# A change to a kernel

A Trainium2 kernel in raw Bass. Each change is traced through the code before it is run; then its result is given, and at the end why.

## The inputs

From the reference program:

~~~python
kernel_name = 'mk_xattn_ffn_d2_seqx_r8_d050d2'
~~~

The reference program's inputs, by name, type and shape:

~~~text
x: float32 [16, 128, 128]
ctx_1024: float32 [16, 128, 128]
fside_BxSx4_0: float32 [16, 128, 4]
L0_xattn_Wq: float32 [1024, 128]
L0_xattn_bq: float32 [1024]
L0_xattn_Wk: float32 [1024, 128]
L0_xattn_bk: float32 [1024]
L0_xattn_Wv: float32 [1024, 128]
L0_xattn_bv: float32 [1024]
L0_xattn_Wo: float32 [128, 1024]
L0_xattn_bo: float32 [128]
L0_xattn_Wg: float32 [16, 8]
L0_xattn_bg: float32 [16]
L0_ffn_w1: float32 [512, 128]
L0_ffn_b1: float32 [512]
L0_ffn_w2: float32 [128, 512]
L0_ffn_b2: float32 [128]
L1_xattn_igate_kernel: float32 [384, 8]
L1_xattn_igate_bias: float32 [8]
L1_xattn_fgate_kernel: float32 [384, 8]
L1_xattn_fgate_bias: float32 [8]
L1_ffn_router_w: float32 [128, 16]
L1_ffn_gate_w: float32 [16, 128, 64]
L1_ffn_up_w: float32 [16, 128, 64]
L1_ffn_down_w: float32 [16, 64, 128]
L1_ffn_shared_gate_w: float32 [128, 128]
L1_ffn_shared_up_w: float32 [128, 128]
L1_ffn_shared_down_w: float32 [128, 128]
~~~

## The kernel

This version passes the check below. Parts that the changes do not touch are left out, as marked.

~~~python
from contextlib import ExitStack
import math
import concourse.bass as bass
from concourse import mybir
F32 = mybir.dt.float32
BF16 = mybir.dt.bfloat16
F16 = mybir.dt.float16
ALU = mybir.AluOpType
ACT = mybir.ActivationFunctionType
AX = mybir.AxisListType
P = 128
B = 16
H0 = 16
DK = 64
HD = H0 * DK
CH = HD // P
# ... lines 17 to 23 stand in the diff
FC = F1 // P
H1 = 8
HW1 = P // H1
# ... lines 27 to 40 left out
G_UP = 4096.0
EXP_LN = "natural_log_exp_and_others"
NSPLIT = 3
def after(eng, sem, value):
    if isinstance(value, int) and value <= 0:
        return
    eng.wait_ge(sem, value)
class Order:
# ... lines 49 to 53 left out
    def add(self, ins):
        self.n += 1
        ins.then_inc(self.sem, 1)
# ... lines 57 to 64 left out
    for half in range(2):
# ... lines 66 to 72 left out
def build(nc, T, out, stage):
    ctx = ExitStack()
    with ctx:
        def sb(name, shape, dt=F32, where=ctx):
            return where.enter_context(nc.sbuf_tensor(name, shape, dt))
        x_sb = sb("x_sb", [P, B, P])
        ctx_sb = sb("ctx_sb", [P, B, P])
        ctxT2 = sb("ctxT2", [P, 2, B, P], F16)
        ident = sb("ident", [P, P])
# ... lines 82 to 85 left out
        steps = dict(dve=Order(ctx.enter_context(nc.semaphore("dve_order"))),
                     pool=Order(ctx.enter_context(nc.semaphore("pool_order"))),
                     asked=ctx.enter_context(nc.semaphore("sqrt_asked")),
                     shift=sb("ln_shift", [P, B]),
# ... lines 90 to 145 left out
        else:
            s_out = ctx.enter_context(nc.semaphore("s_out"))
            with nc.Block() as block:
                @block.sync
                def _(sp):
                    sp.dma_start(out.rearrange("b s d -> s b d"), x_sb[:]).then_inc(s_out, 16)
                    sp.wait_ge(s_out, 16)
def attention_phases(nc, T, sb, scope, x_sb, ctx_sb, ctxT2, ident, identb, bnst, mv, rstd, later, steps):
    buf = dict(
        xT2=sb("xT2", [P, 2, B, P], F16, scope),
        wT2=sb("wT2", [P, 3, 2, CH, P], F16, scope),
        woT=sb("woT", [P, CH, P], F32, scope),
        kron2=sb("kron2", [P, 2, H0, GN], F16, scope),
        spin=sb("spin", [P, B, P], F16, scope),
        spun=sb("spun", [P, 2, H0, P], F16, scope),
        biasT=sb("biasT", [P, 3 * CH], F32, scope),
# ... lines 162 to 170 left out
        emb2=sb("emb2", [P, 2, 2, NG, P], F16, scope),
# ... lines 172 to 177 left out
def prepare_phase(nc, T, sb, scope, x_sb, ctx_sb, ctxT2, ident, identb, bnst, mv, rstd, steps,
# ... lines 179 to 186 left out
    place = sb("place", [P, B, 4], F32, scope)
    area = sb("area", [P, B, 2], F32, scope)
    repeat = sb("repeat", [P, NG, P], F32, scope)
    kinds = sb("kinds", [P, B, P], F32, scope)
    kind2 = sb("kind2", [P, 2], F32, scope)
    delta32 = sb("delta32", [P, GN], F32, scope)
    shift = sb("shift", [P, 1], F32, scope)
# ... lines 194 to 209 left out
    angle = sb("angle", [P, 2 * P], F32, scope)
    turned = sb("turned", [P, 2 * P], F32, scope)
    rounds = sb("rounds", [P, 2 * P], F32, scope)
# ... lines 213 to 219 stand in the diff
    mix_hi = sb("mix_hi", [P, H0, TERMS], F16, scope)
    mix2 = sb("mix2", [P, H0, TERMS], F16, scope)
    mixer = sb("mixer", [P, H0, HALF, TERMS], F16, scope)
    spun_hi = sb("spun_hi", [P, 4, 4 * P], F16, scope)
# ... lines 224 to 234 left out
    boxes_ready, repeat_ready, kinds_ready, beta_psum, beta_ready, picked_psum, picked_read, sizes_ready = (
        sem(n) for n in ("boxes_ready", "repeat_ready", "kinds_ready", "beta_psum", "beta_ready", "picked_psum", "picked_read", "sizes_ready"))
# ... lines 237 to 253 left out
        k, half = divmod(n - 4, 2) if n < 8 else (2, n - 12)
        return wT2[:, k, 0, 4 * half:4 * half + 4], wT2[:, k, 1, 4 * half:4 * half + 4], W_UP
    def flat(a):
        return a.rearrange("p g m -> p (g m)")
    picks = psA[:, 0:2].rearrange("p a (x t) -> p (a x) t", t=2)
    mix_psum = psA[:, 2, 0:2 * H0].rearrange("p (a h) -> p a h", a=2)
# ... lines 260 to 268 stand in the diff
        @block.sync
        def _(sp):
            sp.dma_start(box[:], T["fside_BxSx4_0"].rearrange("b s c -> s b c")).then_inc(box_in, 16)
            sp.dma_start(x_sb[:], T["x"].rearrange("b s d -> s b d")).then_inc(x_in, 16)
# ... lines 273 to 277 left out
        def _(act):
            act.dma_start(wgh[:, 0:8], T["L0_xattn_Wg"]).then_inc(wgh_in, 16)
            with nc.allow_non_contiguous_dma(reason="16 words of bg, once"):
                act.dma_start(wgh[:, 8:9], T["L0_xattn_bg"].rearrange("(h o) -> h o", o=1)).then_inc(wgh_in, 16)
            nc.scalar.preload_act_table(ACT.Ln)
            act.wait_ge(boxes_ready, 1)
            nc.scalar.copy(half_of_kinds(0), columns_of_places()).then_inc(kinds_ready, 1)
            def beta_out(t):
                act.wait_ge(beta_psum, t + 1)
                nc.scalar.copy(beta[:, 4 * t:4 * t + 4], psB[:, t]).then_inc(beta_ready, 1)
# ... lines 288 to 295 left out
            nc.scalar.activation(wgp[:], wgp_psum, ACT.Copy, scale=G_UP).then_inc(wgp_ready, 1)
# ... lines 297 to 337 left out
            nc.scalar.copy(spin_hi[:], angle[:]).then_inc(spin_hi_ready, 1)
            nc.scalar.preload_act_table(ACT.Exp)
            act.wait_ge(wave_ready, 1)
            nc.scalar.copy(emb2[:, 0, 0], wave[:, 0]).then_inc(emb_hi, 1)
# ... lines 342 to 348 left out
        def _(pool):
# ... lines 350 to 363 left out
            pool.dma_start(bo_in[:], T["L0_xattn_bo"].rearrange("(o n) -> o n", o=1)
                           .to_broadcast([P, P])).then_inc(bias_in, 16)
# ... lines 366 to 376 left out
            for t in range(4):
                b = 4 * t + 2
                g.tensor_scalar(xn[:, b], x_sb[:, b], mv[:, b, 0:1], rstd[:, b:b + 1],
                                ALU.subtract, ALU.mult).then_inc(xn_pool, 1)
# ... lines 381 to 392 left out
        def _(dve):
            order = steps["dve"].on(dve)
            v = nc.vector
            dve.wait_ge(ident_ready, 2)
# ... lines 397 to 405 stand in the diff
            order.sync()
            order.add(v.tensor_scalar(place[:, :, 0:2], place[:, :, 0:2], 0.5, None, ALU.mult))
            order.add(v.tensor_scalar(place[:, :, 2:4], place[:, :, 2:4], 1.0, None, ALU.add))
# ... lines 409 to 428 left out
            for a, kind in enumerate((6, 2)):
                order.add(v.tensor_copy(wide[:, a, 0:12].rearrange("h (n t d) -> h n t d", n=NSPLIT, d=2),
                                        wgh[:, kind:kind + 2].unsqueeze(1).unsqueeze(3)
# ... lines 432 to 444 stand in the diff
            order.add(v.tensor_scalar(shift[:], shift[:], COS_SHIFT - 1.0, 1.0, ALU.mult, ALU.add))
            order.then(v.tensor_reduce(own[:].rearrange("p g b u -> p (g b u)"), picked[:], AX.X, ALU.add))
            order.add(v.tensor_copy(alpha[:, 0:B], own[:, :, :, 0].rearrange("p g b -> p b g")))
            order.add(v.tensor_scalar(least2[:], shift[:], 1e-3, None, ALU.mult))
# ... lines 449 to 483 left out
            def low_half(n):
                dve.wait_ge(hi_ready, n + 1)
                hi, lo, up = halves(n)
                v.scalar_tensor_tensor(out=lo, in0=psT[:, n % 3], scalar=up, in1=hi, op0=ALU.mult,
                                       op1=ALU.subtract).then_inc(lo_ready, 1)
# ... lines 489 to 496 left out
            v.scalar_tensor_tensor(out=flat(mix2[:]), in0=flat(mix_hi[:]), scalar=less_mix[:, 0:1],
                                   in1=flat(mix[:, 0]), op0=ALU.mult, op1=ALU.add).then_inc(mix2_ready, 1)
# ... lines 499 to 506 left out
            v.scalar_tensor_tensor(out=rounds[:], in0=rounds[:], scalar=ROUND, in1=turned[:], op0=ALU.subtract,
                                   op1=ALU.subtract).then_inc(rounds_ready, 1)
# ... lines 509 to 513 left out
            v.scalar_tensor_tensor(out=flat(whole[:].rearrange("p b g m -> p (b g) m")),
                                   in0=flat(whole[:].rearrange("p b g m -> p (b g) m")), scalar=ROUND,
                                   in1=flat(turns[:].rearrange("p b g m -> p (b g) m")), op0=ALU.subtract,
                                   op1=ALU.subtract).then_inc(frac_ready, 1)
            for t in range(4):
                for b in range(4 * t, 4 * t + XN_DVE):
                    v.tensor_scalar(xn[:, b], x_sb[:, b], mv[:, b, 0:1], rstd[:, b:b + 1],
                                    ALU.subtract, ALU.mult).then_inc(xn_dve, 1)
# ... lines 522 to 529 left out
            v.tensor_scalar(biasT[:], psA[:, 3, 0:3 * CH], W_UP, None, ALU.mult).then_inc(biasT_ready, 1)
# ... lines 531 to 540 left out
                                       op1=ALU.add).then_inc(spun_ready, 1)
        @block.tensor
# ... lines 543 to 549 stand in the diff
                                      repeat[:, g], place[:],
                                      start=(g == 0), stop=(g == NG - 1), skip_group_check=True)
# ... lines 552 to 559 left out
            for j in range(2):
                mm = nc.tensor.transpose(psT[:, 2, j], sizes[:, HALF * j:HALF * j + HALF]
                                         .rearrange("p q c -> p (q c)"), ident[:])
            mm.then_inc(sizes_psum, 1)
            pe.wait_ge(wider_ready, 1)
# ... lines 565 to 571 stand in the diff
            def turn(n, blocks):
                if n >= 3:
# ... lines 574 to 591 left out
            nc.tensor.transpose(psA[:, 3, 0:3 * CH], biases[:], ident[0:3 * CH, 0:3 * CH]).then_inc(bias_psum, 1)
# ... lines 593 to 626 left out
def attention_loop(nc, T, sb, scope, x_sb, ctxT2, identb, ident, bnst, mv, later, steps,
                   xT2, wT2, woT, kron2, spin, spun, biasT, bo_row, beta, alpha, gamma, least2,
                   arg, turns, whole, wave, emb2, vx2):
    def sem(name):
        return scope.enter_context(nc.semaphore(name))
# ... lines 632 to 649 stand in the diff
    max_psum, negmax_ready, score_psum, prob_ready, geo_psum, gprob_ready, gphi_ready, gplo_ready = (
        sem(n) for n in ("max_psum", "negmax_ready", "score_psum", "prob_ready", "geo_psum", "gprob_ready",
                         "gphi_ready", "gplo_ready"))
    pv_psum, rsum_ready, att_ready, attT_psum, attT_ready, op_psum, x1_ready, stat_ready = (
        sem(n) for n in ("pv_psum", "rsum_ready", "att_ready", "attT_psum", "attT_ready", "op_psum",
# ... lines 655 to 662 left out
    def heads(u):
        first = 2 * HG * (u // 2) + u % 2
# ... lines 665 to 670 stand in the diff
        return a.rearrange("p g m -> p (g m)")
    def pair_flat(a):
        return a.rearrange("p b g m -> p (b g m)")
    with nc.Block() as block:
# ... lines 675 to 691 left out
        def _(pool):
# ... lines 693 to 695 left out
            def low_emb(g, par):
                pool.wait_ge(emb_hi, g)
                gated()
                nc.gpsimd.tensor_tensor(emb2[:, par, 1], wave[:, par], emb2[:, par, 0],
                                        ALU.subtract).then_inc(emb_lo_odd if par else emb_lo_even, 2)
# ... lines 701 to 708 stand in the diff
                                        ALU.add).then_inc(x_biased, 1)
            def slots(b, par, half):
# ... lines 711 to 720 left out
        def _(pe):
            mm_ = nc.tensor.matmul
            def upper(a):
                return a.bitcast(BF16).rearrange("p (n two) -> p n two", two=2)[:, :, 1]
            def rows_of(h):
                return slice(DK * (h % 2), DK * (h % 2) + DK)
            def transposed_proj(k, src, b, half, into, done):
# ... lines 728 to 734 stand in the diff
            def q_proj(b, half, into):
                transposed_proj(0, xT2, b, half, into, qp_psum)
            def k_proj(b, half, into):
# ... lines 738 to 751 stand in the diff
            def scores(par, pair):
                for j in range(HG):
                    for odd in range(2):
                        h = heads(2 * pair + odd)[j]
                        mm_(psS[odd][:, j], kT[rows_of(h), par, h // 2], qT[rows_of(h), par, h // 2],
                            start=(j == 0), stop=False, skip_group_check=True)
                for odd in range(2):
                    for j in range(HG):
# ... lines 760 to 802 stand in the diff
                nxt = 1 - par
                pe.wait_ge(negmax_ready, UN * b + 2)
                after(pe, prob_ready, UN * b)
                pe.wait_ge(k_ready, 2 * b + 2)
                pe.wait_ge(q_ready, 2 * b + 2)
                scores(par, 0)
                maxima(par, 1)
                after(pe, emb_lo_odd if par else emb_lo_even, b + 1 if par else b)
                after(pe, gprob_ready, UN * b)
                geometry(b, par, half, 0)
# ... lines 813 to 897 stand in the diff
            def logs(g, par):
                act.wait_ge(clip_ready, g - 1)
# ... lines 900 to 904 left out
            def waves(g, par):
                act.wait_ge(frac_ready, g - 1)
                after(act, emb_lo_odd if par else emb_lo_even, g - 1 if par else g - 2)
                nc.scalar.activation(wave[:, par], whole[:, par], ACT.Sin, scale=-TURN).then_inc(wave_ready, 1)
            def high_emb(g, par):
# ... lines 910 to 921 stand in the diff
                exponentials(b, 0)
                exponentials(b, 1)
# ... lines 924 to 927 left out
                v_hi(b, par, 1)
                if par == 1 and made(b + 1):
# ... lines 930 to 939 stand in the diff
                exponentials(b, 2)
# ... lines 941 to 953 stand in the diff
                    nc.scalar.preload_act_table(ACT.Exp)
                elif par == 1 and made(b + 1):
                    waves(b + 2, 1)
# ... lines 957 to 977 stand in the diff
                got = psV[:].rearrange("p a m -> p (a m)")[:, 0:HG * (DK + 1)].rearrange("p (h e) -> p h e", h=HG)
                v.reciprocal(rsum[:, u % 2], got[:, :, DK]).then_inc(rsum_ready, 1)
                dve.wait_ge(rsum_ready, UN * b + u + 1)
                after(dve, attT_psum, 2 * b - 2)
# ... lines 982 to 1000 stand in the diff
            def distance(g, par):
                after(dve, turns_ready, g - 3)
                after(dve, whole_ready, g - 3)
                for n in range(NG):
                    ins = v.tensor_scalar(arg[:, par, n], beta[:, g], alpha[:, g, n:n + 1], gamma[:, g, n:n + 1],
                                          ALU.subtract, ALU.mult)
                ins.then_inc(dist_ready, 1)
# ... lines 1008 to 1016 left out
            def fraction(g, par):
                dve.wait_ge(whole_ready, g - 1)
                dve.wait_ge(turns_ready, g - 1)
# ... lines 1020 to 1039 stand in the diff
                    if known(b, 0):
# ... lines 1041 to 1047 stand in the diff
                    whole_cycles(b + 2, 1)
                    fraction(b + 2, 1)
# ... lines 1050 to 1062 stand in the diff
                normalise(b, par, 1)
                if not first:
                    residual(b - 1)
# ... lines 1066 to 1069 left out
                    quantise_weights(nc, dve, steps["dve"].on(dve), later, 2)
            over_batches(nc.vector, slots)
            for u in (2, 3):
# ... lines 1073 to 1079 stand in the diff
    if stage == 0:
        dve.wait_ge(later["ffn_in"], 16 * 4)
        order.add(v.tensor_reduce(ws[:, 0:FC], w1[:], AX.X, ALU.max, apply_absolute_value=True))
# ... lines 1083 to 1108 left out
def layernorm_all(v, steps, count, order, dve, first, bnst, mv, rstd, eps=LN_EPS):
# ... lines 1110 to 1114 left out
    v.scalar_tensor_tensor(out=steps["shift"][:], in0=mv[:, :, 0], scalar=-1.0, in1=rstd[:], op0=ALU.mult,
                           op1=ALU.mult).then_inc(steps["shift_ready"], 1)
ACT_XN = 1
def dve_normalises(v, steps, t, xn, x_sb, mv, rstd):
    for b in range(4 * t, 4 * t + 4 - ACT_XN):
        v.tensor_scalar(xn[:, b], x_sb[:, b], mv[:, b, 0:1], rstd[:, b:b + 1],
                        ALU.subtract, ALU.mult).then_inc(steps["dve_xn"], 1)
# ... lines 1122 to 1131 left out
def stack_part(eng, dest, halves, place, part, sem, chunks=range(GH1)):
# ... lines 1133 to 1137 left out
def ffn_phase(nc, T, sb, scope, x_sb, ctx_sb, ctxT2, ident, identb, bnst, mv, rstd, steps, later, ahead):
    TG = 4
    NT = B // TG
    BY_ACT = (2, 2, 2, FC)
    def sem(name):
        return scope.enter_context(nc.semaphore(name))
# ... lines 1144 to 1174 left out
    with nc.Block() as block:
        @block.sync
        def _(sp):
            gk, gb, w_in = later["gk"], later["gb"], later["gate_in"]
            for k, name in enumerate(("L1_xattn_igate", "L1_xattn_fgate")):
                with nc.allow_non_contiguous_dma(reason="small gate weights, once"):
                    sp.dma_start(gk[:, :, k], T[name + "_kernel"].rearrange("(s p) h -> p s h", p=P)).then_inc(w_in, 16)
                sp.dma_start(gb[:, k], T[name + "_bias"].rearrange("(o h) -> o h", o=1)
                             .to_broadcast([P, H1])).then_inc(w_in, 16)
# ... lines 1184 to 1192 left out
        def _(act):
# ... lines 1194 to 1196 left out
            nc.scalar.copy(q1T[:], psW[:, :, 0:P]).then_inc(qT_ready, 1)
            act_normalises(nc, act, steps, 1, xn, x_sb, rstd)
            act.wait_ge(qT_psum, 2)
            nc.scalar.copy(q2T[:], psW[:, :, 0:P]).then_inc(qT_ready, 1)
# ... lines 1201 to 1231 left out
        def _(dve):
# ... lines 1233 to 1246 left out
            v.tensor_reduce(top[:, 0:1], rowmax, AX.X, ALU.max).then_inc(top_ready, 1)
# ... lines 1248 to 1257 left out
            for t in range(NT):
                dve.wait_ge(xf_ready, t + 1)
                order.then(v.tensor_scalar(xf[:, t % 2], xf[:, t % 2], 255.0, ROUND, ALU.min, ALU.add))
                v.tensor_scalar(xq[:, TG * t:TG * t + TG].rearrange("p b d -> p (b d)"), xf[:, t % 2], ROUND,
                                None, ALU.subtract).then_inc(xq_ready, 1)
# ... lines 1263 to 1279 left out
            def residual(t):
                dve.wait_ge(back_psum, t + 1)
                xs = x_sb[:, TG * t:TG * t + TG]
                v.tensor_tensor(xs, xs, psT[t % 2][:], ALU.add).then_inc(y_done, 1)
# ... lines 1284 to 1304 left out
        def _(pe):
            mm_ = nc.tensor.matmul
# ... lines 1307 to 1355 left out
def mlstm_phase(nc, T, sb, scope, x_sb, ctx_sb, ctxT2, ident, identb, bnst, mv, rstd, steps, later, ahead):
    G = 2
    GH = H1 // G
    VW = HW1 + 1
    RING = 3
    PARTS = ((0, 0), (0, 1), (1, 0))
    LOW_AT = (3, 6, 9, 12)
    def sem(name):
        return scope.enter_context(nc.semaphore(name))
# ... lines 1365 to 1395 left out
    def place(b):
        return HALF * (b % 2) + b // 2
    def rows_of(a, row):
        return a[row:row + 97:32].rearrange("k j b q -> k (j b) q")
    with ExitStack() as prep, nc.Block() as block:
# ... lines 1401 to 1506 left out
        def _(pe):
            mm_ = nc.tensor.matmul
# ... lines 1509 to 1536 left out
    with ExitStack() as loop, nc.Block() as block:
        psA = [loop.enter_context(nc.psum_tensor(f"psMA{i}", [P, GH, P], F32)) for i in range(RING)]
        psS = [loop.enter_context(nc.psum_tensor(f"psMS{i}", [P, GH, P], F32)) for i in range(RING)]
# ... lines 1540 to 1545 left out
        def flat(a):
            return a.rearrange("p j n -> p (j n)")
# ... lines 1548 to 1580 left out
        def _(pe):
            mm_ = nc.tensor.matmul
            def exponents(b):
# ... lines 1584 to 1591 left out
                for j in range(GH):
                    for g in range(G):
                        at = 32 * (2 * (b % 2) + g)
                        mm = mm_(psA[(G * b + g) % RING][:, j], rowW[at:at + 2 * NSPLIT, j, b // 2],
                                 rowX[at:at + 2 * NSPLIT, j, b // 2], start=False, stop=(j == GH - 1),
                                 skip_group_check=True)
# ... lines 1598 to 1608 left out
            def values(b):
                pe.wait_ge(clo_ready, G * b + G)
                after(pe, n_ready, b - 1)
                for h in range(H1):
                    for c_part, v_part in PARTS:
                        mm = mm_(psN[b % 2][:, h], cmat2[:, b % 3, c_part, h % 2, h // 2], v2[:, v_part, b, h],
                                 start=(h == 0 and c_part + v_part == 0), stop=(h == H1 - 1 and c_part == 1),
                                 skip_group_check=True)
# ... lines 1617 to 1653 left out
        def _(dve):
            v = nc.vector
            def weigh(b, g):
                n = G * b + g
                dve.wait_ge(d_ready, n + 1)
                dve.wait_ge(s_psum, n + 1)
                after(dve, clo_ready, n - 2 * G + 1)
                v.scalar_tensor_tensor(out=flat(cmat[:, b % 2, g]), in0=flat(psS[n % RING][:]), scalar=HW1 ** -0.5,
                                       in1=flat(decay[:, g]), op0=ALU.mult, op1=ALU.mult).then_inc(c_ready, 1)
# ... lines 1663 to 1720 left out
def moe_phase(nc, sb, scope, x_sb, ident, identb, bnst, mv, rstd, steps, later, out):
    TG = 4
    NT = B // TG
    K3 = NSPLIT * E1
    RING = 4
    BANKS = 2
# ... lines 1727 to 1729 left out
    def sem(name):
        return scope.enter_context(nc.semaphore(name))
# ... lines 1732 to 1736 left out
    prob = sb("prob4", [P, B, E1], F32, scope)
# ... lines 1738 to 1750 left out
    psG = [scope.enter_context(nc.psum_tensor(f"psEG{i}", [P, TG * P], F32)) for i in range(BANKS)]
# ... lines 1752 to 1770 left out
    def flat(a):
        return a.rearrange("p b d -> p (b d)")
    with nc.Block() as block:
# ... lines 1774 to 1856 left out
        def _(dve):
# ... lines 1858 to 1898 left out
            def residual(t):
                dve.wait_ge(down_done, (EC + 1) * (t + 1))
                xs = flat(x_sb[:, TG * t:TG * t + TG])
                v.scalar_tensor_tensor(out=xs, in0=flat(psY[t % 2][:]), scalar=W_UP ** -2, in1=xs,
                                       op0=ALU.mult, op1=ALU.add).then_inc(y_ready, 1)
# ... lines 1904 to 1922 left out
        def _(pe):
            mm_ = nc.tensor.matmul
# ... lines 1925 to 2031 left out
~~~

## The check

Each version is built for the chip and then run in the instruction-level simulator with its race detector on. The run must end, and the outputs must be finite and agree with the reference within bounds. A version can fail by a data race, a semaphore race, a deadlock, NaN or inf, wrong values, a read of memory that it has not written, or a refusal by the build. The simulator fills memory that was never written with NaN and refuses most reads of bytes that still belong to an earlier tile.

## Change 1, to the kernel above

~~~diff
--- before.py
+++ after.py
@@ -17,7 +17,9 @@
 HG = 4
 UN = H0 // HG
 NG = 4
-GN = P // NG
+SIDES = 2
+GN = P // (NG * SIDES)
+PAIR = 2 * HG
 HALF = B // 2
 TERMS = P // HALF
 F1 = 512
@@ -213,7 +215,7 @@
     spin_hi = sb("spin_hi", [P, 2 * P], F16, scope)
     spin2 = sb("spin2", [P, 2 * P], F16, scope)
     wgh = sb("wgh", [H0, 9], F32, scope)
-    wgk = sb("wgk", [H0, 4, GN], F32, scope)
+    wgk = sb("wgk", [H0, SIDES, 2, 2, GN], F32, scope)
     wide = sb("wide", [H0, 2, TERMS], F32, scope)
     wider = sb("wider", [H0, 2, HALF, TERMS], F32, scope)
     mix = sb("mix", [P, 2, H0, TERMS], F32, scope)
@@ -260,9 +262,9 @@
     wgp_psum = psA[:, 2, 2 * H0:3 * H0]
     sizes_bank = psT[:, 2, 0:2].rearrange("p j m -> p (j m)")
     def half_of_kinds(a):
-        return kinds[:, :, 2 * GN * a:2 * GN * a + 2 * GN].rearrange("p b (t n) -> p b t n", n=GN)
+        return kinds[:, :, 4 * GN * a:4 * GN * a + 4 * GN].rearrange("p b (t n) -> p b t n", n=2 * GN)
     def columns_of_places():
-        return place[:, :, 0:2].unsqueeze(3).to_broadcast([P, B, 2, GN])
+        return place[:, :, 0:2].unsqueeze(3).to_broadcast([P, B, 2, 2 * GN])
     def spun_bank(c):
         return psB[:, c % 4].rearrange("p (j h) m -> p j (h m)", j=2)
     with nc.Block() as block:
@@ -397,9 +399,11 @@
             order.add(v.tensor_reduce(kind2[:], ident[:].rearrange("p (a t n) -> p t a n", a=2, t=2),
                                       AX.XY, ALU.add))
             order.add(v.tensor_reduce(term[:], ident[:].rearrange("p (q c) -> p c q", c=TERMS), AX.X, ALU.add))
-            v.tensor_copy(repeat[:].rearrange("p g (k n) -> p g k n", n=GN),
-                          ident[:].rearrange("p (g n) -> p g n", n=GN).unsqueeze(2)
-                          .to_broadcast([P, NG, NG, GN])).then_inc(repeat_ready, 1)
+            for z in range(SIDES):
+                half = slice(z * P // SIDES, (z + 1) * P // SIDES)
+                v.tensor_copy(repeat[:, :, half].rearrange("p g (k n) -> p g k n", n=GN),
+                              ident[:, half].rearrange("p (g n) -> p g n", n=GN).unsqueeze(2)
+                              .to_broadcast([P, NG, 4, GN])).then_inc(repeat_ready, 1)
             dve.wait_ge(box_in, 16)
             order.add(v.tensor_tensor(place[:, :, 0:2], box[:, :, 0:2], box[:, :, 2:4], ALU.add))
             order.add(v.tensor_tensor(place[:, :, 2:4], box[:, :, 2:4], box[:, :, 0:2], ALU.subtract))
@@ -432,13 +436,14 @@
                                         .to_broadcast([H0, NSPLIT, 2, 2])))
             order.add(v.tensor_copy(wide[:, 0, 12:14], wgh[:, 8:9].to_broadcast([H0, 2])))
             for k in range(2):
-                order.add(v.tensor_copy(wgk[:, 2 * k:2 * k + 2], wgh[:, 4 * k:4 * k + 2].unsqueeze(2)
-                                        .to_broadcast([H0, 2, GN])))
+                order.add(v.tensor_copy(wgk[:, :, :, k], wgh[:, 4 * k:4 * k + 2].unsqueeze(1).unsqueeze(3)
+                                        .to_broadcast([H0, SIDES, 2, GN])))
             order.sync()
             v.tensor_copy(wider[:], wide[:].unsqueeze(2).to_broadcast([H0, 2, HALF, TERMS])
                           ).then_inc(wider_ready, 1)
             dve.wait_ge(picked_psum, 1)
-            order.add(v.tensor_reduce(shift[:], ident[:, P // 2:], AX.X, ALU.add))
+            order.add(v.tensor_reduce(shift[:], ident[:].rearrange("p (y a n) -> p a y n", a=2, n=GN)[:, 1],
+                                      AX.XY, ALU.add))
             order.then(v.tensor_tensor(picked[:], picks, kind2[:].unsqueeze(1).to_broadcast([P, NG * B * 2, 2]),
                                        ALU.mult))
             v.engine_nop().then_inc(picked_read, 1)
@@ -543,7 +548,7 @@
         def _(pe):
             pe.wait_ge(ident_ready, 2)
             pe.wait_ge(boxes_ready, 1)
-            pe.wait_ge(repeat_ready, 1)
+            pe.wait_ge(repeat_ready, SIDES)
             for g in range(NG):
                 mm = nc.tensor.matmul(psA[:, 0:2].rearrange("p a m -> p (a m)")[:, 4 * B * g:4 * B * g + 4 * B]
                                       .rearrange("p (b t) -> p b t", t=4),
@@ -565,7 +570,7 @@
             pe.wait_ge(picked_read, 1)
             for a in range(2):
                 nc.tensor.transpose(mix_psum[:, a], wider[:, a].rearrange("h q c -> h (q c)"), ident[0:H0, 0:H0])
-            nc.tensor.transpose(wgp_psum, wgk[:].rearrange("h k n -> h (k n)"),
+            nc.tensor.transpose(wgp_psum, wgk[:].rearrange("h z t a n -> h (z t a n)"),
                                 ident[0:H0, 0:H0]).then_inc(wider_psum, 1)
             for t in range(1, 4):
                 betas(t)
@@ -632,18 +637,20 @@
     qT = sb("qT", [P, 2, CH, P], F32, scope)
     kT = sb("kT", [P, 2, CH, P], F32, scope)
     negmax = sb("negmax", [P, 2, HG], BF16, scope)
-    prob = sb("prob", [P, 2, HG, P], F32, scope)
-    gprob = sb("gprob", [P, 2, HG, P], F32, scope)
-    gprob2 = sb("gprob2", [P, 2, 2, HG, P], F16, scope)
+    prob = sb("prob", [P, 2, 2, HG, P], F32, scope)
+    gprob = sb("gprob", [P, 2, PAIR, P], F32, scope)
+    gprob2 = sb("gprob2", [P, 2, 2, PAIR, P], F16, scope)
     rsum = sb("rsum", [P, 2, HG], F32, scope)
     att = sb("att", [P, 2, H0, DK], F32, scope)
     attT = sb("attT", [P, CH, P], F32, scope)
     def bank(name):
         return scope.enter_context(nc.psum_tensor(name, [P, HG, P], F32))
-    psG, psV = bank("psG"), bank("psV")
-    psM = [bank("psM0"), bank("psM1")]
+    psV = bank("psV")
+    psG = [scope.enter_context(nc.psum_tensor(f"psG{z}", [P, PAIR, P // SIDES], F32)) for z in range(SIDES)]
     psS = [bank("psS0"), bank("psS1")]
-    aux = [bank("aux0"), bank("aux1")]
+    aux = [bank("aux0"), bank("aux1"), bank("aux2")]
+    psM = [[aux[2], aux[0]], [aux[0], aux[1]]]
+    psO = psV[:, HG - 1]
     pool_gate = sem("pool_gate")
     qp_psum, q_ready, kp_psum, k_ready, vp_psum, vhi_ready, v_ready = (
         sem(n) for n in ("qp_psum", "q_ready", "kp_psum", "k_ready", "vp_psum", "vhi_ready", "v_ready"))
@@ -665,6 +672,8 @@
         return [first + 2 * j for j in range(HG)]
     def unit(a, u):
         return a[:, heads(u)[0]:heads(u)[-1] + 1:2]
+    def side(a, z):
+        return a[..., z * P // SIDES:(z + 1) * P // SIDES]
     def made(b):
         return not (isinstance(b, int) and b >= B)
     def flat(a):
@@ -701,8 +710,9 @@
             def low_gprob(b, u):
                 pool.wait_ge(gphi_ready, UN * b + u + 1)
                 gated()
-                nc.gpsimd.tensor_tensor(gprob2[:, u % 2, 1], gprob[:, u % 2], gprob2[:, u % 2, 0],
-                                        ALU.subtract).then_inc(gplo_ready, 1)
+                pair, z = divmod(u, SIDES)
+                nc.gpsimd.tensor_tensor(side(gprob2[:, pair, 1], z), side(gprob[:, pair], z),
+                                        side(gprob2[:, pair, 0], z), ALU.subtract).then_inc(gplo_ready, 1)
             def add_bias(t):
                 rows = x_sb[:, 4 * t:4 * t + 4]
                 nc.gpsimd.tensor_tensor(rows, rows, bo_row[:].unsqueeze(1).to_broadcast([P, 4, P]),
@@ -728,7 +738,7 @@
                 for j in range(4):
                     c = 4 * half + j
                     for w_part, x_part in ((0, 0), (0, 1), (1, 0)):
-                        mm = mm_(aux[into][:, j], wT2[:, k, w_part, c], src[:, x_part, b],
+                        mm = mm_(into[:, j], wT2[:, k, w_part, c], src[:, x_part, b],
                                  start=(j == 0 and w_part + x_part == 0),
                                  stop=(j == 3 and w_part == 1), skip_group_check=True)
                 mm.then_inc(done, 1)
@@ -738,14 +748,15 @@
                 transposed_proj(1, ctxT2, b, half, into, kp_psum)
             def v_proj(b, half, into):
                 for n, (x_part, w_part) in enumerate(((0, 0), (0, 1), (1, 0))):
-                    mm = mm_(aux[into][:], ctxT2[:, x_part, b], wT2[:, 2, w_part, 4 * half:4 * half + 4],
+                    mm = mm_(into[:], ctxT2[:, x_part, b], wT2[:, 2, w_part, 4 * half:4 * half + 4],
                              start=(n == 0), stop=(n == 2))
                 mm.then_inc(vp_psum, 1)
             def maxima(par, pair):
+                into = psM[pair]
                 for j in range(HG):
                     for odd in range(2):
                         h = heads(2 * pair + odd)[j]
-                        mm = mm_(psM[odd][:, j], upper(qT[rows_of(h), par, h // 2]),
+                        mm = mm_(into[odd][:, j], upper(qT[rows_of(h), par, h // 2]),
                                  upper(kT[rows_of(h), par, h // 2]), start=True, stop=True)
                         if j == HG - 1:
                             mm.then_inc(max_psum, 1)
@@ -760,43 +771,49 @@
                         mm = mm_(psS[odd][:, j], negmax[:, odd, j:j + 1].to_broadcast([P, P]), identb[:],
                                  start=False, stop=(j == HG - 1), skip_group_check=True)
                     mm.then_inc(score_psum, 1)
-            def geometry(b, par, half, u):
-                mm_(psG[:], spin[:, b], unit(spun[:, half], u), start=True, stop=False, skip_group_check=True)
+            def geometry(b, par, half, pair):
+                of_pair = slice(PAIR * pair, PAIR * pair + PAIR)
+                for z in range(SIDES):
+                    mm_(psG[z][:], spin[:, b], side(spun[:, half, of_pair], z), start=True, stop=False,
+                        skip_group_check=True)
                 for g in range(NG):
                     for e_part, w_part in ((0, 0), (0, 1), (1, 0)):
-                        mm = mm_(psG[:, :, GN * g:GN * g + GN], emb2[:, par, e_part, g],
-                                 unit(kron2[:, w_part], u), start=False,
-                                 stop=(g == NG - 1 and e_part == 1), skip_group_check=True)
-                mm.then_inc(geo_psum, 1)
+                        end = g == NG - 1 and e_part == 1
+                        for z in range(SIDES):
+                            rows = slice(z * P // SIDES, (z + 1) * P // SIDES)
+                            mm = mm_(psG[z][:, :, GN * g:GN * g + GN], emb2[rows, par, e_part, g],
+                                     kron2[rows, w_part, of_pair], start=False, stop=end, skip_group_check=True)
+                            if end:
+                                mm.then_inc(geo_psum, 1)
             def pv(par, u):
                 v = psV[:].rearrange("p a m -> p (a m)")
                 for j, h in enumerate(heads(u)):
                     for p_part, v_part in ((0, 0), (0, 1), (1, 0)):
-                        mm = mm_(v[:, j * (DK + 1):(j + 1) * (DK + 1)], gprob2[:, u % 2, p_part, j],
+                        mm = mm_(v[:, j * (DK + 1):(j + 1) * (DK + 1)], gprob2[:, u // 2, p_part, h % PAIR],
                                  vx2[:, par, v_part, h], start=(j == 0 and p_part + v_part == 0),
                                  stop=(j == HG - 1 and p_part == 1), skip_group_check=True)
                 mm.then_inc(pv_psum, 1)
             def att_turn(par, half, into):
                 for j in range(4):
                     c = 4 * half + j
-                    mm = nc.tensor.transpose(aux[into][:, j], att[:, par, 2 * c:2 * c + 2], ident[:])
+                    mm = nc.tensor.transpose(into[:, j], att[:, par, 2 * c:2 * c + 2], ident[:])
                 mm.then_inc(attT_psum, 1)
-            def out_part(bank, chunks):
+            def out_part(into, chunks):
                 for c in chunks:
-                    mm = mm_(bank[:, 0], attT[:, c], woT[:, c], start=(c == 0), stop=(c == CH - 1))
+                    mm = mm_(into, attT[:, c], woT[:, c], start=(c == 0), stop=(c == CH - 1))
                 return mm
-            def out_proj(into):
-                out_part(aux[into], range(CH)).then_inc(op_psum, 1)
+            def out_proj():
+                out_part(psO, range(CH)).then_inc(op_psum, 1)
             def wait_pv(b, u):
                 pe.wait_ge(v_ready, 2 * b + u // 2 + 1)
-                pe.wait_ge(gplo_ready, UN * b + u + 1)
+                pe.wait_ge(gplo_ready, UN * b + 2 * (u // 2) + 2)
                 after(pe, att_ready, UN * b + u)
-            q_proj(0, 0, 0)
-            k_proj(0, 0, 1)
+            q_proj(0, 0, aux[2])
+            k_proj(0, 0, aux[0])
+            q_proj(0, 1, psS[0])
+            k_proj(0, 1, aux[1])
             pe.wait_ge(q_ready, 1)
-            q_proj(0, 1, 0)
             pe.wait_ge(k_ready, 1)
-            k_proj(0, 1, 1)
             maxima(0, 0)
             def slots(b, par, half):
                 first, last = known(b, 0), known(b, B - 1)
@@ -813,85 +830,81 @@
                 if not first:
                     wait_pv(b - 1, 2)
                     pv(nxt, 2)
-                after(pe, x1_ready, b - 1)
-                v_proj(b, 0, 0)
-                v_proj(b, 1, 1)
-                pe.wait_ge(gprob_ready, UN * b + 1)
-                geometry(b, par, half, 1)
+                v_proj(b, 0, aux[2])
+                pe.wait_ge(negmax_ready, UN * b + 3)
+                v_proj(b, 1, aux[0])
                 if not first:
                     wait_pv(b - 1, 3)
                     pv(nxt, 3)
+                    pe.wait_ge(negmax_ready, UN * b + 4)
+                    att_turn(nxt, 0, aux[1])
+                if not last:
                     pe.wait_ge(v_ready, 2 * b + 1)
-                    att_turn(nxt, 0, 0)
-                if not last:
+                    q_proj(b + 1, 0, aux[2])
                     pe.wait_ge(v_ready, 2 * b + 2)
-                    q_proj(b + 1, 0, 1)
-                    after(pe, attT_ready, 2 * b - 1)
-                    k_proj(b + 1, 0, 0)
+                    k_proj(b + 1, 0, aux[0])
                 pe.wait_ge(negmax_ready, UN * b + 4)
                 pe.wait_ge(prob_ready, UN * b + 2)
                 scores(par, 1)
                 pe.wait_ge(gprob_ready, UN * b + 2)
-                geometry(b, par, half, 2)
+                geometry(b, par, half, 1)
                 wait_pv(b, 0)
                 pv(par, 0)
+                if not first:
+                    pe.wait_ge(att_ready, UN * b)
+                    pe.wait_ge(attT_ready, 2 * b - 1)
+                    att_turn(nxt, 1, aux[1])
                 if not last:
                     pe.wait_ge(q_ready, 2 * (b + 1) + 1)
-                if not first:
-                    pe.wait_ge(att_ready, UN * b)
-                    att_turn(nxt, 1, 1)
-                if not last:
                     pe.wait_ge(k_ready, 2 * (b + 1) + 1)
                     maxima(nxt, 0)
-                pe.wait_ge(gprob_ready, UN * b + 3)
-                geometry(b, par, half, 3)
                 wait_pv(b, 1)
                 pv(par, 1)
                 if not last:
-                    k_proj(b + 1, 1, 0)
                     after(pe, attT_ready, 2 * b)
-                    q_proj(b + 1, 1, 1)
+                    k_proj(b + 1, 1, aux[1])
+                    pe.wait_ge(negmax_ready, UN * (b + 1) + 1)
+                    q_proj(b + 1, 1, aux[2])
                 if not first:
-                    if not last:
-                        pe.wait_ge(k_ready, 2 * (b + 1) + 2)
                     pe.wait_ge(attT_ready, 2 * b)
-                    out_proj(0)
+                    after(pe, x1_ready, b - 1)
+                    out_proj()
             over_batches(nc.tensor, slots)
             pe.wait_ge(att_ready, UN * (B - 1) + 2)
-            att_turn((B - 1) % 2, 0, 1)
+            att_turn((B - 1) % 2, 0, aux[1])
             wait_pv(B - 1, 2)
             pv((B - 1) % 2, 2)
             pe.wait_ge(attT_ready, 2 * B - 1)
-            out_part(psM[0], range(0, CH // 2))
+            out_part(aux[2][:, 0], range(0, CH // 2))
             wait_pv(B - 1, 3)
             pv((B - 1) % 2, 3)
-            pe.wait_ge(x1_ready, B - 1)
             pe.wait_ge(att_ready, UN * B)
-            att_turn((B - 1) % 2, 1, 0)
+            att_turn((B - 1) % 2, 1, aux[0])
             pe.wait_ge(attT_ready, 2 * B)
-            out_part(psM[0], range(CH // 2, CH)).then_inc(op_psum, 1)
+            out_part(aux[2][:, 0], range(CH // 2, CH)).then_inc(op_psum, 1)
         @block.scalar
         def _(act):
             def q_out(b, par, half, frm):
                 act.wait_ge(qp_psum, 2 * b + half + 1)
                 for j in range(4):
                     c = 4 * half + j
-                    ins = nc.scalar.activation(qT[:, par, c], aux[frm][:, j], ACT.Identity, bias=biasT[:, c:c + 1])
+                    ins = nc.scalar.activation(qT[:, par, c], frm[:, j], ACT.Identity, bias=biasT[:, c:c + 1])
                 ins.then_inc(q_ready, 1)
             def v_hi(b, par, half):
                 act.wait_ge(vp_psum, 2 * b + half + 1)
                 after(act, pv_psum, UN * (b - 1))
                 nc.scalar.copy(vx2[:, par, 0, 8 * half:8 * half + 8, 0:DK],
-                               aux[half][:].rearrange("p a m -> p (a m)").rearrange("p (h e) -> p h e", e=DK)
+                               aux[0 if half else 2][:].rearrange("p a m -> p (a m)").rearrange("p (h e) -> p h e", e=DK)
                                ).then_inc(vhi_ready, 1)
             def attT_out(b, half, frm):
                 act.wait_ge(attT_psum, 2 * b + half + 1)
                 after(act, op_psum, b)
-                nc.scalar.copy(attT[:, 4 * half:4 * half + 4], aux[frm][:]).then_inc(attT_ready, 1)
+                nc.scalar.copy(attT[:, 4 * half:4 * half + 4], frm[:]).then_inc(attT_ready, 1)
             def gprob_hi(b, u):
+                pair, z = divmod(u, SIDES)
                 act.wait_ge(gprob_ready, UN * b + u + 1)
-                after(act, pv_psum, UN * b + u - 1)
-                nc.scalar.copy(gprob2[:, u % 2, 0], gprob[:, u % 2]).then_inc(gphi_ready, 1)
+                after(act, pv_psum, UN * (b - 1) + 2 * pair + 2)
+                nc.scalar.copy(side(gprob2[:, pair, 0], z), side(gprob[:, pair], z)).then_inc(gphi_ready, 1)
             def square(g, par):
                 act.wait_ge(dist_ready, g - 1)
                 nc.scalar.activation(arg[:, par], arg[:, par], ACT.Square).then_inc(square_ready, 1)
@@ -910,12 +923,12 @@
                 after(act, wave_ready, g - 1)
                 after(act, geo_psum, UN * (g - 1))
                 nc.scalar.copy(emb2[:, par, 0], wave[:, par]).then_inc(emb_hi, 1)
-            q_out(0, 0, 0, 0)
-            q_out(0, 0, 1, 0)
+            q_out(0, 0, 0, aux[2])
+            q_out(0, 0, 1, psS[0])
             def exponentials(b, u):
                 act.wait_ge(score_psum, UN * b + u + 1)
-                after(act, gprob_ready, UN * b + u - 1)
-                nc.scalar.activation(prob[:, u % 2], psS[u % 2][:], ACT.Exp,
+                after(act, gprob_ready, UN * (b - 1) + 2 * (u // 2) + 2)
+                nc.scalar.activation(prob[:, u // 2, u % 2], psS[u % 2][:], ACT.Exp,
                                      scale=DK ** -0.5 / W_UP ** 2).then_inc(prob_ready, 1)
             def slots(b, par, half):
                 first, last = known(b, 0), known(b, B - 1)
@@ -930,10 +943,10 @@
                     log_cycles(b + 1, 0)
                     log_cycles(b + 2, 1)
                 if not first:
-                    attT_out(b - 1, 0, 0)
+                    attT_out(b - 1, 0, aux[1])
                 gprob_hi(b, 1)
                 if not last:
-                    q_out(b + 1, 1 - par, 0, 1)
+                    q_out(b + 1, 1 - par, 0, aux[2])
                 if par == 0 and made(b + 2):
                     square(b + 2, 0)
                     square(b + 3, 1)
@@ -941,13 +954,13 @@
                 exponentials(b, 3)
                 gprob_hi(b, 2)
                 if not first:
-                    attT_out(b - 1, 1, 1)
+                    attT_out(b - 1, 1, aux[1])
                 if par == 1 and made(b + 1):
                     waves(b + 1, 0)
                     high_emb(b + 1, 0)
                 gprob_hi(b, 3)
                 if not last:
-                    q_out(b + 1, 1 - par, 1, 1)
+                    q_out(b + 1, 1 - par, 1, aux[2])
                 if par == 0 and made(b + 2):
                     logs(b + 2, 0)
                     logs(b + 3, 1)
@@ -957,21 +970,23 @@
                     nc.scalar.preload_act_table(ACT.Exp)
             over_batches(nc.scalar, slots)
             nc.scalar.preload_act_table(ACT.Sqrt)
-            attT_out(B - 1, 0, 1)
-            attT_out(B - 1, 1, 0)
+            attT_out(B - 1, 0, aux[1])
+            attT_out(B - 1, 1, aux[0])
         @block.vector
         def _(dve):
             v = nc.vector
             def neg_max(b, u):
                 dve.wait_ge(max_psum, UN * b + u + 1)
                 after(dve, score_psum, UN * b + u - 1)
-                v.tensor_reduce(negmax[:, u % 2], psM[u % 2][:], AX.X, ALU.max, negate=True).then_inc(negmax_ready, 1)
+                v.tensor_reduce(negmax[:, u % 2], psM[u // 2][u % 2][:], AX.X, ALU.max, negate=True).then_inc(negmax_ready, 1)
             def weigh(b, u):
-                dve.wait_ge(prob_ready, UN * b + u + 1)
+                pair, z = divmod(u, SIDES)
+                dve.wait_ge(prob_ready, UN * b + 2 * pair + 2)
                 dve.wait_ge(geo_psum, UN * b + u + 1)
-                after(dve, gplo_ready, UN * b + u - 1)
-                v.scalar_tensor_tensor(out=flat(gprob[:, u % 2]), in0=flat(psG[:]), scalar=1e-6 * G_UP,
-                                       in1=flat(prob[:, u % 2]), op0=ALU.max,
+                after(dve, gplo_ready, UN * (b - 1) + u + 1)
+                v.scalar_tensor_tensor(out=side(gprob[:, pair].rearrange("p (j o) n -> p j o n", o=2), z),
+                                       in0=psG[z][:].rearrange("p (j o) n -> p j o n", o=2), scalar=1e-6 * G_UP,
+                                       in1=side(prob[:, pair].rearrange("p o j n -> p j o n"), z), op0=ALU.max,
                                        op1=ALU.mult).then_inc(gprob_ready, 1)
             def normalise(b, par, u):
                 dve.wait_ge(pv_psum, UN * b + u + 1)
@@ -982,19 +997,19 @@
                 v.tensor_tensor(unit(att[:, par], u), got[:, :, 0:DK],
                                 rsum[:, u % 2].unsqueeze(2).to_broadcast([P, HG, DK]),
                                 ALU.mult).then_inc(att_ready, 1)
-            def k_out(b, par, half, frm):
+            def k_out(b, par, half):
                 dve.wait_ge(kp_psum, 2 * b + half + 1)
                 bk = biasT[:, CH + 4 * half:CH + 4 * half + 4].unsqueeze(2).to_broadcast([P, 4, P])
-                v.tensor_tensor(kT[:, par, 4 * half:4 * half + 4], aux[frm][:], bk, ALU.add).then_inc(k_ready, 1)
+                v.tensor_tensor(kT[:, par, 4 * half:4 * half + 4], aux[half][:], bk, ALU.add).then_inc(k_ready, 1)
             def v_lo(b, par, half):
                 dve.wait_ge(vhi_ready, 2 * b + half + 1)
                 v.tensor_tensor(vx2[:, par, 1, 8 * half:8 * half + 8, 0:DK],
-                                aux[half][:].rearrange("p a m -> p (a m)").rearrange("p (h e) -> p h e", e=DK),
+                                aux[0 if half else 2][:].rearrange("p a m -> p (a m)").rearrange("p (h e) -> p h e", e=DK),
                                 vx2[:, par, 0, 8 * half:8 * half + 8, 0:DK], ALU.subtract).then_inc(v_ready, 1)
-            def residual(b, bank=aux[0]):
+            def residual(b, frm=psO):
                 dve.wait_ge(op_psum, b + 1)
                 dve.wait_ge(x_biased, 4)
-                v.tensor_tensor(x_sb[:, b], x_sb[:, b], bank[:, 0], ALU.add).then_inc(x1_ready, 1)
+                v.tensor_tensor(x_sb[:, b], x_sb[:, b], frm, ALU.add).then_inc(x1_ready, 1)
                 dve.wait_ge(x1_ready, b + 1)
                 v.bn_stats(bnst[:, b], x_sb[:, b]).then_inc(stat_ready, 1)
                 v.tensor_reduce(later["rowmax"][:, b], x_sb[:, b], AX.X, ALU.max).then_inc(max_ready, 1)
@@ -1020,20 +1035,20 @@
                 v.scalar_tensor_tensor(out=flat(whole[:, par]), in0=flat(whole[:, par]), scalar=ROUND,
                                        in1=flat(turns[:, par]), op0=ALU.subtract,
                                        op1=ALU.subtract).then_inc(frac_ready, 1)
-            k_out(0, 0, 0, 1)
-            k_out(0, 0, 1, 1)
+            k_out(0, 0, 0)
+            k_out(0, 0, 1)
             neg_max(0, 0)
             neg_max(0, 1)
             def slots(b, par, half):
                 first, last = known(b, 0), known(b, B - 1)
                 neg_max(b, 2)
+                neg_max(b, 3)
                 weigh(b, 0)
+                weigh(b, 1)
                 if not first:
                     normalise(b - 1, 1 - par, 2)
-                neg_max(b, 3)
                 v_lo(b, par, 0)
                 v_lo(b, par, 1)
-                weigh(b, 1)
                 if not first:
                     normalise(b - 1, 1 - par, 3)
                 if par == 0 and made(b + 2):
@@ -1041,7 +1056,7 @@
                         distance(b + 2, 0)
                     distance(b + 3, 1)
                 if not last:
-                    k_out(b + 1, 1 - par, 0, 0)
+                    k_out(b + 1, 1 - par, 0)
                 if par == 1 and made(b + 1):
                     whole_cycles(b + 1, 0)
                     fraction(b + 1, 0)
@@ -1050,13 +1065,12 @@
                 if known(b, B - 2):
                     quantise_weights(nc, dve, steps["dve"].on(dve), later, 0)
                 weigh(b, 2)
+                weigh(b, 3)
                 normalise(b, par, 0)
                 if not last:
                     neg_max(b + 1, 0)
-                weigh(b, 3)
-                if not last:
-                    k_out(b + 1, 1 - par, 1, 0)
                     neg_max(b + 1, 1)
+                    k_out(b + 1, 1 - par, 1)
                 if par == 0 and made(b + 2):
                     clip(b + 2, 0)
                     clip(b + 3, 1)
@@ -1073,7 +1087,7 @@
                 normalise(B - 1, (B - 1) % 2, u)
             dve.wait_ge(stat_ready, B - 1)
             aggregate(v, steps["dve"].on(dve), mv, bnst, range(B - 1))
-            residual(B - 1, psM[0])
+            residual(B - 1, aux[2][:, 0])
 def quantise_weights(nc, dve, order, later, stage):
     v = nc.vector
     w1, w2, ws, wr = later["w1"], later["w2"], later["ws"], later["wr"]
~~~

### Trace

1. Hunks in order.
 - Constants: `SIDES = 2`, `GN` 32 → 16, `PAIR = 8`.
 - `wgk` becomes `[H0, 2, 2, 2, 16]`; `half_of_kinds` and `columns_of_places` are rewritten with `4 * GN` and `2 * GN`.
 - `repeat` is built in two copies, each incrementing `repeat_ready`; the PE waits for `SIDES`. `wgk` copies, the `shift` reduce and the `wgp_psum` transpose follow the new layout.
 - `prob`, `gprob`, `gprob2` double. PSUM: `psV`, `psG[0..1]`, `psS[0..1]`, `aux[0..2]`; `psM` aliases `aux`; `psO = psV[:, HG - 1]`.
 - `low_gprob`, projections, `maxima`, `geometry`, `pv`, `out_proj`, `wait_pv`, the start-up and the slot order on PE.
 - ACT: `frm` operands, `gprob_hi`, `exponentials` waits.
 - DVE: `neg_max`, `weigh`, `k_out`, `v_lo`, `residual` and slot order; the tail `residual(B - 1, aux[2][:, 0])`.

2. Layout in the prepare phase. `4 * GN` is 64 and `2 * GN` is 32, so `half_of_kinds` has the numbers it had. Rows are now (z, t, a, n) of sizes 2, 2, 2, 16, total 128. `wgk[:, :, :, k]` is `[16, 2, 2, 16]`, fed by `wgh[:, 4k:4k+2]` broadcast as `[16, 2, 2, 16]`. Kind t sits on bit 5, as `kind2` sums it. `shift` picks a = 1, both y, over `[P, 2, 16]` with `AX.XY`. Shapes agree. The lines that fill `delta32` are left out, so its GN = 16 form cannot be confirmed.

3. `repeat`: for z, `repeat[:, :, half]` has 64 columns, (k n) = 4 × 16; the source is `ident[:, half]` as (g n) = 4 × 16. Column 64z + 16k + n takes source 64z + 16g + n. In `geometry`, rows of side z yield queries written to `psG[z][:, :, 16g:16g+16]`, query 64z + 16g + n. These agree, and both increments are covered by `pe.wait_ge(repeat_ready, SIDES)`.

4. PSUM space: `psG[z]` is 8 × 64 × 4 = 2048 bytes, one bank. Banks: 1 + 2 + 2 + 3 = 8. It fits. SBUF growth is 12 KiB in the three probability buffers, less the smaller `kron2`; the total cannot be formed.

5. Head order: `weigh` writes `gprob[:, pair]` viewed as (j o), so head 2j + o, and reads `prob[:, pair]` as `p o j n -> p j o n`. `psG` holds heads in order from `kron2[rows, w_part, of_pair]`. `pv` reads `h % PAIR`. For u = 3: heads 9, 11, 13, 15 give 1, 3, 5, 7. Consistent. VectorE reads one PSUM tensor and one SBUF tensor, legal.

6. The `aux` ring, middle slot b. `maxima(par, 1)` writes aux0 and aux1: aux0 last held pair 0's odd scores, read before `negmax_ready` 4b+2; aux1 held `k_proj(b, 1)`, read before `k_ready` 2b+2. Both waits precede. `v_proj(b, 0, aux[2])` follows `q_ready` 2b+2. `v_proj(b, 1, aux[0])` follows negmax 4b+3. `att_turn(nxt, 0, aux[1])` follows 4b+4. `q_proj` and `k_proj` of b+1 follow `v_ready` 2b+1 and 2b+2. `maxima(nxt, 0)` follows the b+1 half-0 `q_ready` and `k_ready`. `att_turn(nxt, 1, aux[1])` follows `attT_ready` 2b−1; `k_proj(b+1, 1, aux[1])` follows `attT_ready` 2b; `q_proj(b+1, 1, aux[2])` follows negmax 4(b+1)+1. Every reuse of aux is guarded.

7. Start-up and tail. `q_proj(0, 1, psS[0])` is read by `q_out`; `scores(0, 0)` comes after `q_ready` 2. In the tail, aux2 and aux0 last held V, and `wait_pv(15, 2)` has `v_ready` 32. aux1 was freed by `attT_ready` 30 in slot 15. Closed.

8. Could it deadlock? DVE's `neg_max(b, 3)` needs `score_psum` 4b+2 and `max_psum` 4b+4, both issued at the top of the PE slot. `pv(par, 0)` needs `gplo_ready` 4b+2, hence `weigh(b, 1)` and `gprob_hi(b, 1)`; ACT passes `attT_out(b-1, 0)` first, whose `attT_psum` and `op_psum` b−1 were issued earlier. `weigh(b, 2)` needs geometry of pair 1, issued before `pv(par, 0)`. `normalise(b, 0)` releases `pv(par, 1)`; `k_out(b+1, 1)` comes after it. `out_proj` needs `x1_ready` b−1, from slot b−1. No cycle among the printed lines; the Pool slot's order is partly left out.

9. Half-buffer WARs: `gprob_hi(b, u)` waits `pv_psum` 4(b−1) + 2·pair + 2, so both pv of that pair are over. `weigh` waits `gplo_ready` 4(b−1)+u+1. `exponentials(b, u)` waits gprob 4(b−1) + 2·pair + 2, so both weighs that read that half of `prob` are done. These close.

10. `psO` is columns 384..511 of `psV`; `pv` uses columns 0..259. The bytes are disjoint, but it is one 2 KiB bank. The groups themselves do not interleave on the PE: `out_proj` starts after `pv(par, 1)` ends, so `start=True` harms no open group.

11. Question: is the DVE kept off that bank while the PE writes `psO`? Slot b on the PE ends: `pv(par, 1)`; the k and q projections; `pe.wait_ge(attT_ready, 2 * b)`; `after(pe, x1_ready, b - 1)`; `out_proj()`. On the DVE, `normalise(b, par, 1)` waits `pv_psum` 4b+2, then reads `psV` in `v.reciprocal` and `v.tensor_tensor`, incrementing `att_ready` to 4b+2. `out_proj` does not wait for that value. The negmax 4(b+1)+1 wait is met before `normalise(b, 1)` in DVE order, so it implies nothing. `x1_ready` b−1 is `residual(b - 2)`, earlier still.

12. Last trip, b = 15: no projections stand between. After `pv(par, 1)` the PE needs `attT_ready` 30 and `x1_ready` 14. `x1_ready` 14 comes from slot 14, and `attT_ready` 30 comes from ACT work that does not depend on `pv(15, 1)`. So eight matmuls may write the `psV` bank just as the DVE begins reading that unit.

13. The converse: `residual(b - 1)` reads `psO` after `normalise(b, 1)`. In slot b+1, `wait_pv(b, 2)` asks `att_ready` 4b+2, then `pv(nxt, 2)` writes the bank. The removed `after(pe, x1_ready, b - 1)` before `v_proj` used to order such a read; its replacement before `out_proj` comes after these pv. No wait of `scores`, `maxima` or `geometry` implies `x1_ready` b. After the loop, no `pe.wait_ge(x1_ready, B - 1)` stands before `pv(15, 2)`, so it may write while `residual(14)` reads.

14. The Trainium skill's PSUM page says that two engines touching one bank and quadrant at once collide even at disjoint columns, and that the guard must go by bank. The prepare phase does this: `v.engine_nop().then_inc(picked_read, 1)` holds back transposes into other columns of `psA`, where `picks` is read.

15. Weighing: layouts, aux reuse and counts close; the `psV` bank shared by `pv` and `psO` is left unordered in both directions, from slot 1 on. Wrong values are not expected from disjoint columns in the simulator. A PSUM bank conflict between PE writes and DVE reads is the forecast; the remaining doubt is whether the detector works by bank or by bytes.

Verdict before the run: it fails with a data race (chance of passing: 35 in 100).

### Result

The version was refused by the build.

~~~text
AssertionError: scalar_tensor_tensor: in1 lowers to [[2048, 128], [128, 4], [512, 2], [1, 64]], which has 3 free dimensions of more than one element; the compiler back end takes at most two besides the partition dimension (contiguous dimensions merge: slice or rearrange the operand so that they do, or issue one scalar_tensor_tensor per outer index) (the compiler back end: "ScalarTensorTensor instruction requires 2D or 3D inputs")
  line 1085, in _: over_batches(nc.vector, slots)
  line 66, in over_batches: slots(b, b, 0)
  line 1046, in slots: weigh(b, 0)
  line 987, in weigh: v.scalar_tensor_tensor(out=side(gprob[:, pair].rearrange("p (j o) n -> p j o n", o=2), z),
~~~

## Trying a fix

The message refuses `in1` of the first `weigh(b, 0)`. Change 1 gave `prob` axes pair, o, j, n. `rearrange("p o j n -> p j o n")` then steps j by P = 128, o by HG * P = 512 and n by 1 over counts 4, 2, 64: nothing merges. Beside it, `gprob` steps j by 256 and o by 128, so both merge into eight heads, and `psG[z]` is contiguous. A repair can store `prob` in head order. `exponentials` can write unit u to heads `u % 2`, `u % 2 + 2` and so on; its output has two free dimensions, and one weighing per side remains. No other printed `scalar_tensor_tensor` has this slip. The patch also orders both directions of the shared `psV` bank, found in steps 11 to 13 and hidden by the refusal.

~~~diff
--- before.py
+++ after.py
@@ -638,5 +638,5 @@
     kT = sb("kT", [P, 2, CH, P], F32, scope)
     negmax = sb("negmax", [P, 2, HG], BF16, scope)
-    prob = sb("prob", [P, 2, 2, HG, P], F32, scope)
+    prob = sb("prob", [P, 2, PAIR, P], F32, scope)
     gprob = sb("gprob", [P, 2, PAIR, P], F32, scope)
     gprob2 = sb("gprob2", [P, 2, 2, PAIR, P], F16, scope)
@@ -829,4 +829,5 @@
                 geometry(b, par, half, 0)
                 if not first:
+                    after(pe, x1_ready, b - 1)
                     wait_pv(b - 1, 2)
                     pv(nxt, 2)
@@ -868,9 +869,10 @@
                 if not first:
                     pe.wait_ge(attT_ready, 2 * b)
-                    after(pe, x1_ready, b - 1)
+                    pe.wait_ge(att_ready, UN * b + 2)
                     out_proj()
             over_batches(nc.tensor, slots)
             pe.wait_ge(att_ready, UN * (B - 1) + 2)
             att_turn((B - 1) % 2, 0, aux[1])
+            pe.wait_ge(x1_ready, B - 1)
             wait_pv(B - 1, 2)
             pv((B - 1) % 2, 2)
@@ -929,5 +931,5 @@
                 act.wait_ge(score_psum, UN * b + u + 1)
                 after(act, gprob_ready, UN * (b - 1) + 2 * (u // 2) + 2)
-                nc.scalar.activation(prob[:, u // 2, u % 2], psS[u % 2][:], ACT.Exp,
+                nc.scalar.activation(prob[:, u // 2, u % 2:PAIR:2], psS[u % 2][:], ACT.Exp,
                                      scale=DK ** -0.5 / W_UP ** 2).then_inc(prob_ready, 1)
             def slots(b, par, half):
@@ -985,7 +987,6 @@
                 dve.wait_ge(geo_psum, UN * b + u + 1)
                 after(dve, gplo_ready, UN * (b - 1) + u + 1)
-                v.scalar_tensor_tensor(out=side(gprob[:, pair].rearrange("p (j o) n -> p j o n", o=2), z),
-                                       in0=psG[z][:].rearrange("p (j o) n -> p j o n", o=2), scalar=1e-6 * G_UP,
-                                       in1=side(prob[:, pair].rearrange("p o j n -> p j o n"), z), op0=ALU.max,
+                v.scalar_tensor_tensor(out=side(gprob[:, pair], z), in0=psG[z][:], scalar=1e-6 * G_UP,
+                                       in1=side(prob[:, pair], z), op0=ALU.max,
                                        op1=ALU.mult).then_inc(gprob_ready, 1)
             def normalise(b, par, u):
~~~

All three operands of `weigh` become eight heads by 64 columns, two free dimensions at most, and `prob` keeps its size. The `att_ready` wait needs only `pv(par, 1)` and earlier work; the `x1_ready` waits need the residual of the slot before, or slot 15 in the tail, so no cycle appears. The main risk is a later fault that the refusal hid, in the left-out `delta32` or Pool lines or in the reordered slots. That leaves a pass likely but not certain. Chance of passing: 77 in 100.

The patched version passed the check.

The pass confirms the layout repair: `weigh` builds and the outputs agree in the simulator; the patched version was not run on a chip. The `psV` waits follow the bank rule but were not tested alone, so their need is not proven. They give up overlap of `out_proj()` with `normalise(b, par, 1)`. The forecast's "needs only `pv(par, 1)` and earlier work" is false: on the DVE `k_out(b + 1, 1 - par, 1)` comes first and needs the later `k_proj`, still issued before `out_proj()`.

## Why change 1 failed

The limit comes from the build message: a `scalar_tensor_tensor` operand may keep at most two free dimensions of more than one element, after contiguous ones merge. Before the change, `in1=flat(prob[:, u % 2])` was one contiguous run of a single unit, so the limit could not be reached. A permuted view changes only the order in which the steps are listed; it does not move the data into that order.

On a chip. The build refuses this version, so no program exists and nothing reaches a chip.

The trace in hindsight. Step 5 went wrong. It quoted the `p o j n -> p j o n` view, checked which head each index names, and closed with "VectorE reads one PSUM tensor and one SBUF tensor, legal." Legality was taken from the memories alone; the steps of the view were never written out. Step 15 repeats the slip where it says that the layouts close.

Steps 10 to 14 named a second fault, the `psV` bank shared with `psO`. The build stopped first, so no run tested that fault. By the bank rule of the PSUM page it is likely real, and the patched version orders both directions.

Step 13 is also loose: the removed `after(pe, x1_ready, b - 1)` guarded `aux[0]`, where the residual was then read, and stood after `pv(nxt, 2)`, so it never ordered a `psV` read.

Step 2 misread one shape, without bearing on the result. In the new `shift` reduce, `a=2` and `n=GN` leave y = 128 / (2·16) = 4, so the sum runs over four y and `[P, 4, 16]`, not "both y, over `[P, 2, 16]`".

To carry over. When a change gives a `scalar_tensor_tensor` operand a new view or layout, write each operand as step and count pairs, merge what is contiguous, and count the free dimensions of more than one element that remain: the build takes at most two.
